# A change to a kernel

A Trainium2 kernel in raw Bass. Each change is traced through the code before it is run; then its result is given, and at the end why.

## The inputs

From the reference program:

~~~python
kernel_name = 'mk_cond_seq_d2_seqx_r2_79ede9'
~~~

The reference program's inputs, by name, type and shape:

~~~text
x: float32 [64, 128, 512]
cond_2048: float32 [64, 1024]
mask_BxSx1_fk1: float32 [64, 128, 1]
mask_BxS_ff1: float32 [64, 128]
L0_cond_ln_w: float32 [512]
L0_cond_ln_b: float32 [512]
L0_cond_Wq: float32 [512, 512]
L0_cond_bq: float32 [512]
L0_cond_Wk: float32 [512, 512]
L0_cond_bk: float32 [512]
L0_cond_Wv: float32 [512, 512]
L0_cond_bv: float32 [512]
L0_cond_W_emb: float32 [1024, 1024]
L0_cond_b_emb: float32 [1024]
L0_cond_ln2_w: float32 [512]
L0_cond_ln2_b: float32 [512]
L0_cond_W_out: float32 [512, 512]
L0_cond_b_out: float32 [512]
L1_cond_norm_w: float32 [512]
L1_cond_norm_b: float32 [512]
L1_cond_q_w: float32 [512, 512]
L1_cond_q_b: float32 [512]
L1_cond_k_w: float32 [512, 512]
L1_cond_k_b: float32 [512]
L1_cond_v_w: float32 [512, 512]
L1_cond_v_b: float32 [512]
L1_cond_emb_w: float32 [1024, 1024]
L1_cond_emb_b: float32 [1024]
L1_cond_sb_norm_w: float32 [512]
L1_cond_sb_norm_b: float32 [512]
L1_cond_out_w: float32 [512, 512]
L1_cond_out_b: float32 [512]
~~~

## The kernel

This version passes the check below. Parts that the changes do not touch are left out, as marked.

~~~python
from contextlib import ExitStack
from itertools import islice, zip_longest
import concourse.bass as bass
from concourse import mybir
F32 = mybir.dt.float32
F32R = mybir.dt.float32r
ALU = mybir.AluOpType
ACT = mybir.ActivationFunctionType
AX_X = mybir.AxisListType.X
P = 128
PAIR = 2
RING = 3
RB = 64
BIG = -1000000.0
EPS = 1e-5
ROW_MASK = 96
# ... lines 17 to 19 left out
def seq(per, pair, k):
    return pair * per + k
def f32(ap):
    return ap.bitcast(F32)
def build(nc, T, out):
    x_d, cond_d = T["x"], T["cond_2048"]
    B, S, D = x_d.shape
    TE = cond_d.shape[1]
    NP = B // PAIR
    C = D // P
    H0, H1 = 8, 16
    HC = H1 // C
    D0, D1 = D // H0, D // H1
    KE = TE // P
# ... lines 34 to 37 left out
    with root:
        def sem(name):
            return root.enter_context(nc.semaphore(name))
        def sb(ctx, name, shape, dt=F32):
            return ctx.enter_context(nc.sbuf_tensor(name, shape, dt))
        ps = [root.enter_context(nc.psum_tensor(f"bank{i}", [P, 512], F32)) for i in range(8)]
        w_hi = sb(root, "w_hi", [P, 4, C, D], F32R)
        w_lo = sb(root, "w_lo", [P, 4, C, D], F32R)
        ident = sb(root, "ident", [P, P])
        ones = sb(root, "ones", [RB, P], F32R)
        bias_rows = sb(root, "bias_rows", [RB, 3, D], F32R)
# ... lines 49 to 56 left out
        at = 0
# ... lines 58 to 71 left out
        raw1_in = [sem(f"raw1_in{n}") for n in range(4)]
        with ExitStack() as both:
            raw1 = [sb(both, f"raw1_{n}", [P, C, D]) for n in range(4)]
            with ExitStack() as ctx:
                key_bias = sb(ctx, "key_bias", [P, D], F32R)
                setup(nc, mats[0], T, sem, sb, ps, ident, ones, w_hi, w_lo, bias_rows, key_bias, half_gain,
                      half_shift, vec, vec_rows, n_vec, vcol, mask_col, mask_d, eps, neg_half, B, D, C, KE)
                layer0(nc, ctx, sem, sb, ps, x_d, x1_d, w_hi, w_lo, ident, ones, bias_rows, key_bias,
                       half_gain, half_shift, mask_col, mask_d, eps, neg_half,
                       [T[w] for w, _ in mats[1]], raw1, raw1_in, B, NP, D, C, H0, D0)
            second_weights(nc, mats[1], T, sem, sb, ps, w_hi, w_lo, raw1, raw1_in, bias_rows, qk_bias, vec,
                           vec_rows, vcol, D, C)
        with ExitStack() as ctx:
            layer1(nc, ctx, sem, sb, ps, x1_d, out, w_hi, w_lo, ident, ones, bias_rows, qk_bias,
# ... lines 86 to 90 left out
        last = nc.scalar.activation(w_hi[:, n, c, :], raw[n][:, c, :], ACT.Copy, scale=gain(c))
    return last
def low_part_of(nc, w_hi, w_lo, raw, n, C, gain):
    if gain is None:
        return nc.vector.tensor_tensor(w_lo[:, n], raw[n][:], f32(w_hi[:, n]), ALU.subtract)
    for c in range(C):
        last = nc.vector.scalar_tensor_tensor(w_lo[:, n, c, :], raw[n][:, c, :], gain(c), f32(w_hi[:, n, c, :]),
                                              ALU.mult, ALU.subtract)
    return last
def setup(nc, mats, T, sem, sb, ps, ident, ones, w_hi, w_lo, bias_rows, key_bias, half_gain, half_shift,
          vec, vec_rows, n_vec, vcol, mask_col, mask_d, eps, neg_half, B, D, C, KE):
# ... lines 102 to 108 stand in the diff
        cond = sb(ctx, "cond", [B, KE * P])
        cond_tanh = sb(ctx, "cond_tanh", [B, KE * P])
# ... lines 111 to 124 stand in the diff
        vec_ps, vec_ready = sem("vec_ps"), sem("vec_ready")
        mask_ps, mask_step, mask_out = sem("mask_ps"), sem("mask_step"), sem("mask_out")
        tanh_ready, cond_step = sem("tanh_ready"), sem("cond_step")
        cond_ps, cond_ready = sem("cond_ps"), sem("cond_ready")
        bias_ps, bias_step, split = sem("bias_ps0"), sem("bias_step0"), sem("split0")
        emb_ps, emb_step = sem("emb_ps"), sem("emb_step")
        BIAS_BANKS = (3, 6, 7)
        off = vec_rows["L0_cond_ln_b"][0]
        bias_to = [(bias_rows[0:1, 0, :], bias_rows[32:33, 0, :]), (key_bias[0:1, :], key_bias[32:33, :]),
                   (bias_rows[0:1, 1, :], bias_rows[32:33, 1, :]), (bias_rows[0:1, 2, :], bias_rows[32:33, 2, :])]
        def gain(n):
            return None if n == 3 else lambda c: vcol("L0_cond_ln_w", c)
        loads = [(cond[:], T["cond_2048"]),
                 (mask_in[:, 0, :], T["mask_BxSx1_fk1"].rearrange("b s o -> b (s o)")),
                 (mask_in[:, 1, :], T["mask_BxS_ff1"])]
        for name, (r, n) in vec_rows.items():
            loads.append((vec_in[r:r + n, :], T[name].rearrange("(c p) -> c p", p=P)))
        block = ctx.enter_context(nc.Block())
        @block.sync
        def _(sp):
            for dst, src in loads:
                sp.dma_start(dst, src).then_inc(small_in, 16)
            for n, (w, b) in enumerate(mats):
# ... lines 148 to 159 stand in the diff
                sp.dma_start(mask_d[:, n].rearrange("l b t -> b l t"), f32(part[:])).then_inc(mask_out, 16)
            sp.wait_ge(mask_out, 32)
        @block.gpsimd
        def _(pool):
            nc.gpsimd.memset(ident[:], 0.0).then_inc(zeroed, 1)
            pool.wait_ge(zeroed, 1)
            nc.gpsimd.affine_select(out=ident[:], in_=ident[:], compare_op=ALU.not_equal, fill=1.0, base=0,
# ... lines 167 to 169 left out
            nc.gpsimd.memset(f32(ones[:]), 1.0).then_inc(consts_ready, 1)
            nc.gpsimd.memset(f32(bias_rows[:]), 0.0).then_inc(cleared, 1)
# ... lines 172 to 176 left out
        def _(act):
# ... lines 178 to 181 left out
            act.wait_ge(mask_ps, 1)
            nc.scalar.activation(mask_col[:], ps[1][:, 0:2 * B].rearrange("p (l b) -> p l b", l=2), ACT.Copy)
            act.wait_ge(cond_ps, 1)
            nc.scalar.activation(cond_T[:], ps[2][:, 0:KE * B].rearrange("p (k b) -> p k b", k=KE),
                                 ACT.Copy, scale=0.5).then_inc(cond_ready, 1)
            act.wait_ge(vec_ready, 1)
            for n in range(4):
                act.wait_ge(raw_in[n], 16)
                high_part(nc, w_hi, raw, n, C, gain(n)).then_inc(split, 1)
        @block.vector
        def _(dve):
            dve.wait_ge(small_in, 16 * len(loads))
# ... lines 194 to 213 stand in the diff
                low_part_of(nc, w_hi, w_lo, raw, n, C, gain(n))
            dve.wait_ge(bias_loaded, 64)
            dve.wait_ge(cleared, 3)
            for n in range(3):
                dve.wait_ge(bias_ps, n + 1)
                last = nc.vector.tensor_tensor(bias_in[:, n, :], ps[BIAS_BANKS[n]][0:1, :], bias_in[:, n, :], ALU.add)
            last.then_inc(bias_step, 1)
            dve.wait_ge(bias_step, 1)
            for n, (hi, lo) in enumerate(bias_to):
                last = nc.vector.tensor_copy(hi, bias_in[:, n, :])
            last.then_inc(bias_step, 1)
            dve.wait_ge(bias_step, 2)
            for n, (hi, lo) in enumerate(bias_to):
                nc.vector.tensor_tensor(lo, bias_in[:, n, :], f32(hi), ALU.subtract)
# ... lines 228 to 234 stand in the diff
                    last = nc.vector.tensor_scalar(shift[:, n, c, :], ps[4 + n][:, (C + c) * B:(C + c + 1) * B],
                                                   vcol(be, C + c), None, ALU.add)
                last.then_inc(emb_step, 1)
                dve.wait_ge(emb_step, 3 * n + 1)
                for c in range(C):
                    nc.vector.tensor_scalar(half_gain[:, n, c, :], one_scale[:, n, c, :], vcol(gw, c), 0.5,
                                            ALU.mult, ALU.mult)
# ... lines 242 to 245 left out
                nc.vector.tensor_scalar(half_shift[:, n], shift[:, n], 0.5, None, ALU.mult).then_inc(emb_step, 1)
        @block.tensor
        def _(pe):
            pe.wait_ge(ident_ready, 1)
            pe.wait_ge(small_in, 16 * len(loads))
            nc.tensor.transpose(ps[0][:, 0:n_vec], vec_in[:], ident[0:n_vec, 0:n_vec]).then_inc(vec_ps, 1)
            for n in range(2):
                last = nc.tensor.transpose(ps[1][:, n * B:(n + 1) * B], mask_in[:, n, :], ident[0:B, 0:B])
            last.then_inc(mask_ps, 1)
            pe.wait_ge(cond_step, 1)
            for k in range(KE):
                last = nc.tensor.transpose(ps[2][:, k * B:(k + 1) * B], cond_tanh[:, k * P:(k + 1) * P],
                                           ident[0:B, 0:B])
            last.then_inc(cond_ps, 1)
            pe.wait_ge(vec_ready, 1)
            for n in range(3):
                pe.wait_ge(raw_in[n], 16)
                for c in range(C):
                    last = nc.tensor.matmul(ps[BIAS_BANKS[n]][0:1, :], vec[:, off + c:off + c + 1], raw[n][:, c, :],
# ... lines 265 to 276 stand in the diff
def second_weights(nc, mats, T, sem, sb, ps, w_hi, w_lo, raw, raw_in, bias_rows, qk_bias, vec, vec_rows, vcol, D, C):
    with ExitStack() as ctx:
        bias_in = sb(ctx, "bias_in1", [1, 2, D])
        bias_loaded = sem("bias_loaded1")
        bias_ps, bias_step, split = sem("bias_ps1"), sem("bias_step1"), sem("split1")
        off = vec_rows["L1_cond_norm_b"][0]
        def gain(n):
            return None if n == 3 else lambda c: vcol("L1_cond_norm_w", c)
        block = ctx.enter_context(nc.Block())
        @block.sync
        def _(sp):
            for n, (w, b) in enumerate(mats[2:]):
                sp.dma_start(bias_in[:, n, :], T[b].rearrange("(o d) -> o d", o=1)).then_inc(bias_loaded, 16)
        @block.tensor
        def _(pe):
            for n in range(3):
                pe.wait_ge(raw_in[n], 16)
# ... lines 294 to 298 left out
                else:
                    for c in range(C):
                        last = nc.tensor.matmul(ps[n][0:1, :], vec[:, off + c:off + c + 1], raw[n][:, c, :],
# ... lines 302 to 304 left out
        def _(act):
            for n in (1, 0, 2, 3):
                act.wait_ge(raw_in[n], 16)
# ... lines 308 to 321 stand in the diff
            dve.wait_ge(bias_step, 1)
            nc.vector.tensor_copy(bias_rows[0:1, 1:3, :], bias_in[:]).then_inc(bias_step, 1)
            dve.wait_ge(bias_step, 2)
            nc.vector.tensor_tensor(bias_rows[32:33, 1:3, :], bias_in[:], f32(bias_rows[0:1, 1:3, :]), ALU.subtract)
def project_rows(nc, w_hi, w_lo, m, a_hi, a_lo, b, bank, C, ones, bias):
    yield nc.tensor.matmul(bank[:, :], ones[:], bias, start=True, stop=False)
    for c in range(C):
        yield nc.tensor.matmul(bank[:, :], a_hi[:, c, b, :], w_hi[:, m, c, :], start=False, stop=False)
        yield nc.tensor.matmul(bank[:, :], a_lo[:, c, b, :], w_hi[:, m, c, :], start=False, stop=False)
        yield nc.tensor.matmul(bank[:, :], a_hi[:, c, b, :], w_lo[:, m, c, :], start=False, stop=(c == C - 1))
# ... lines 332 to 336 left out
        last = nc.tensor.matmul(dst, w_lo[:, m, c, fs], a_hi[:, c], start=False, stop=(c == C - 1))
    return last
def run(steps):
    last = None
    for last in steps:
        pass
    return last
def woven(one, other, n=None):
# ... lines 345 to 352 left out
def layer0(nc, ctx, sem, sb, ps, x_d, x1_d, w_hi, w_lo, ident, ones, bias_rows, key_bias,
           half_gain, half_shift, mask_col, mask_d, eps, neg_half, next_w, next_raw, next_in, B, NP, D, C, H, DH):
    Q, K, V, O = range(4)
    BQ, BV, BO = range(3)
# ... lines 357 to 359 left out
    xr = sb(ctx, "xr", [P, RING, PAIR, D])
    xn = sb(ctx, "xn", [P, PAIR, D])
    xT_hi = sb(ctx, "xT_hi", [P, C, PAIR, P], F32R)
    xT_lo = sb(ctx, "xT_lo", [P, C, PAIR, P], F32R)
    k_neg = sb(ctx, "k_neg", [P, C, PAIR])
    k_exp = sb(ctx, "k_exp", [P, C, PAIR, P])
    q_max = sb(ctx, "q_max", [P, PAIR, H])
    q_exp = sb(ctx, "q_exp", [P, PAIR, D])
    qT = sb(ctx, "qT", [P, PAIR, C, P])
    k_rows = sb(ctx, "k_rows", [P, PAIR, C, P])
# ... lines 370 to 377 left out
    h_hi = sb(ctx, "h_hi", [P, C, PAIR, P], F32R)
    h_lo = sb(ctx, "h_lo", [P, C, PAIR, P], F32R)
    x1 = sb(ctx, "x1", [P, PAIR, D])
    stats = sb(ctx, "stats", [P, PAIR, 6])
# ... lines 382 to 386 left out
    rstd = sb(ctx, "rstd", [P, PAIR])
# ... lines 388 to 391 left out
    seen = sb(ctx, "seen", [P, 1])
    s = {n: sem("l0_" + n) for n in (
# ... lines 394 to 399 left out
    def _(sp):
        sp.wait_ge(s["rows_preset"], 1)
        def load(pair, slot):
            sp.dma_start(xr[:, slot], x_d[bass.ds(pair * PAIR, PAIR)].rearrange("b t d -> t b d")).then_inc(s["x_in"], 16)
            for n, r in enumerate((64, 96)):
                sp.dma_start(f32(mask_rows[r:r + 1, slot, :]),
                             mask_d[0, n, bass.ds(pair * PAIR, PAIR)].rearrange("b t -> (b t)").unsqueeze(0))\
                    .then_inc(s["x_in"], 16)
        load(0, 0)
        load(1, 1)
        for w, dst, arrived in zip(next_w, next_raw, next_in):
            sp.dma_start(dst[:], w.rearrange("(c p) n -> p c n", p=P)).then_inc(arrived, 16)
        def store(prev):
            for b in range(PAIR):
                sp.wait_ge(s["x1"], seq(PAIR, prev, b + 1))
                sp.dma_start(x1_d[prev * PAIR + b], x1[:, b]).then_inc(s["stored"], 16)
            sp.wait_ge(s["stored"], seq(16 * PAIR, prev, 16 * PAIR))
        def body(i, first, more, last):
            if not first:
                store(i - 1)
            if more:
                sp.wait_ge(s["x_in"], seq(48, i, 96))
# ... lines 422 to 425 left out
    def _(pool):
        nc.gpsimd.memset(f32(mask_rows[:]), 1.0).then_inc(s["rows_preset"], 1)
        def inverse_root(n, var, e, to, var_eps_sem, rstd_sem, pair):
            nc.gpsimd.tensor_tensor(e[:], var[:, :, 1], eps[:], ALU.add).then_inc(var_eps_sem, 1)
# ... lines 430 to 436 left out
        def norm(pair):
            pool.wait_ge(s["var"], seq(1, pair, 1))
            inverse_root(1, mv, ve, rstd, s["var_eps"], s["rstd"], pair)
        def low_parts(prev):
            for b in range(PAIR):
                pool.wait_ge(s["h_hi"], seq(PAIR, prev, b + 1))
                nc.gpsimd.tensor_tensor(h_lo[:, :, b, :], hs[:, b], f32(h_hi[:, :, b, :]),
                                        ALU.subtract).then_inc(s["h_lo"], 1)
# ... lines 445 to 456 left out
    def _(dve):
        nc.vector.memset(v[:], 1.0)
        nc.vector.memset(att[:], 0.0).then_inc(s["preset"], 1)
        dve.wait_ge(s["preset"], 1)
        nc.vector.memset(att[0:64, :, :, P:P + 1], 1.0)
        nc.vector.memset(att[64:128, :, :, P + 1:P + 2], 1.0).then_inc(s["preset"], 1)
        def row_stats(pair, slot):
            dve.wait_ge(s["x_in"], seq(48, pair, 48) if not isinstance(pair, int) or pair > 0 else 96)
            for b in range(PAIR):
                nc.vector.bn_stats(stats[:, b], xr[:, slot, b]).then_inc(s["stats"], 1)
            dve.wait_ge(s["stats"], seq(PAIR, pair, PAIR))
# ... lines 468 to 470 left out
            last.then_inc(s["var"], 1)
        def norm(pair, slot):
            dve.wait_ge(s["rstd"], seq(1, pair, 1))
            for b in range(PAIR):
                nc.vector.tensor_scalar(xn[:, b], xr[:, slot, b], mv[:, b, 0:1], rstd[:, b:b + 1], ALU.subtract,
                                        ALU.mult).then_inc(s["xn"], 1)
        def x_low(pair, banks):
            for b in range(PAIR):
                dve.wait_ge(s["xT_hi"], seq(PAIR, pair, b + 1))
                nc.vector.tensor_tensor(xT_lo[:, :, b, :], banks[b][:, :].rearrange("p (c t) -> p c t", c=C),
                                        f32(xT_hi[:, :, b, :]), ALU.subtract).then_inc(s["xT_lo"], 1)
        def end_norm(prev):
            dve.wait_ge(s["y_rstd"], seq(1, prev, 1))
# ... lines 484 to 490 stand in the diff
                for c in range(C):
# ... lines 492 to 507 stand in the diff
                nc.vector.tensor_reduce(k_neg[:, 2 * j:2 * j + 2, :],
                                        ps[j][:, :].rearrange("p (c b t) -> p c b t", c=2, b=PAIR), AX_X, ALU.max,
                                        negate=True).then_inc(s["k_neg"], 1)
        def query_shift(i, b):
            q3 = ps[2 + b][:, :].rearrange("p (h d) -> p h d", h=H)
            dve.wait_ge(s["q_ps"], seq(PAIR, i, b + 1))
            nc.vector.reduce_max(q_max[:, b], q3, AX_X).then_inc(s["q_max"], 1)
            dve.wait_ge(s["q_max"], seq(PAIR, i, b + 1))
# ... lines 516 to 526 stand in the diff
                dve.wait_ge(s["att_ps"], seq(PAIR, i, b + 1))
                for j in range(2):
                    a = ps[banks[j]][:, 0:2 * DV].rearrange("p (c d) -> p c d", c=2)
# ... lines 530 to 569 left out
        def body(i, first, more, last):
            if not first:
                end_norm(i - 1)
            key_maxima(i)
# ... lines 574 to 595 stand in the diff
            for b in range(PAIR):
                act.wait_ge(s["xT_ps"], seq(PAIR, pair, b + 1))
                nc.scalar.activation(xT_hi[:, :, b, :], banks[b][:, :].rearrange("p (c t) -> p c t", c=C),
                                     ACT.Copy).then_inc(s["xT_hi"], 1)
        def key_exps(i):
            for j in range(2):
                act.wait_ge(s["k_neg"], seq(2, i, j + 1))
                for c in (2 * j, 2 * j + 1):
                    for b in range(PAIR):
                        at = (c - 2 * j) * PAIR * P + b * P
# ... lines 606 to 615 stand in the diff
                nc.scalar.activation(th[:, b], g[:, b], ACT.Tanh).then_inc(s["tanh"], 1)
        def h_high(prev):
            for b in range(PAIR):
                act.wait_ge(s["silu"], seq(PAIR, prev, b + 1))
                nc.scalar.activation(h_hi[:, :, b, :], hs[:, b], ACT.Copy).then_inc(s["h_hi"], 1)
# ... lines 621 to 624 left out
        def query_T(i):
            for b in range(PAIR):
                act.wait_ge(s["q_tr"], seq(PAIR, i, b + 1))
                nc.scalar.activation(qT[:, b], ps[(6, 4)[b]][:, :].rearrange("p (c t) -> p c t", c=C),
                                     ACT.Copy).then_inc(s["qT"], 1)
        act.wait_ge(s["preset"], 2)
        x_high(0, (ps[2], ps[3]))
        def body(i, first, more, last):
# ... lines 633 to 649 stand in the diff
    @block.tensor
    def _(pe):
        pe.wait_ge(s["preset"], 2)
        def x_transposed(pair):
            for b in range(PAIR):
                pe.wait_ge(s["xn"], seq(PAIR, pair, b + 1))
                for c in range(C):
                    last = nc.tensor.transpose(ps[2 + b][:, c * P:(c + 1) * P], xn[:, b, c * P:(c + 1) * P], ident[:])
                last.then_inc(s["xT_ps"], 1)
        def z_transposed(prev):
            for b in range(PAIR):
                pe.wait_ge(s["z"], seq(PAIR, prev, b + 1))
# ... lines 662 to 672 stand in the diff
            for f in range(C):
                dst = ps[f // 2][:, (f % 2) * PAIR * P:(f % 2 + 1) * PAIR * P]
                nc.tensor.matmul(dst, key_bias[:, f * P:(f + 1) * P], mask_rows[:, i % RING, :],
                                 start=True, stop=False)
                done = project_features(nc, w_hi, w_lo, K, f, xT_hi, xT_lo, dst, C, False)
                if f % 2:
                    done.then_inc(s["kT_ps"], 1)
# ... lines 680 to 707 stand in the diff
                    pe.wait_ge(s["x1"], seq(PAIR, i - 1, PAIR))
                pe.wait_ge(s["k_rows"], seq(PAIR, i, b + 1))
                pe.wait_ge(s["qT"], seq(PAIR, i, b + 1))
                for c in range(C):
# ... lines 712 to 721 stand in the diff
                                            att[:, b, c, :], start=True, stop=True)
# ... lines 723 to 729 stand in the diff
    BV, BO = 1, 2
    DV = DH + 1
    HB = 512 // P
    HY = H // 2
    xr = sb(ctx, "xr1", [P, RING, PAIR, D])
    xn = sb(ctx, "xn1", [P, PAIR, D])
    xT_hi = sb(ctx, "xT_hi1", [P, C, PAIR, P], F32R)
    xT_lo = sb(ctx, "xT_lo1", [P, C, PAIR, P], F32R)
# ... lines 738 to 740 left out
    stack = sb(ctx, "stack", [P, 2, HC, C, PAIR, P], F32R)
# ... lines 742 to 750 left out
    h_hi = sb(ctx, "h_hi1", [P, C, PAIR, P], F32R)
    h_lo = sb(ctx, "h_lo1", [P, C, PAIR, P], F32R)
    y_out = sb(ctx, "y_out", [P, PAIR, D])
    stats = sb(ctx, "stats1", [P, PAIR, 6])
# ... lines 755 to 759 left out
    rstd = sb(ctx, "rstd1", [P, PAIR])
    rstd_y = sb(ctx, "rstd_y1", [P, PAIR])
    gains = sb(ctx, "gains1", [P, 2, C, PAIR])
    mask_now = sb(ctx, "mask_now1", [P, PAIR])
    seen = sb(ctx, "seen1", [P, 1])
    s = {n: sem("l1_" + n) for n in (
        "preset", "x_in", "stats", "var", "var_eps", "rstd", "xn", "xT_ps", "xT_hi", "xT_lo", "masks",
        "qk_ps", "qk_hi", "qk_lo", "stack", "v_ps", "v", "s_ps", "top", "top_ps", "top_T",
        "shift0", "shift1", "w_ps", "prob", "y_ps", "p_sum", "y", "y_stats", "y_var", "y_var_eps", "y_rstd", "z",
        "z_ps", "gains", "g", "tanh", "silu", "h_hi", "h_lo", "o_ps", "out", "stored")}
    STACK_DMAS = HC * 3 + 1
    QK_BANKS = ((2, 3), (0, 1))
    W_BANKS = (4, 5, 6, 7)
# ... lines 773 to 776 left out
    O_BANKS = (4, 5)
    X_BANKS = (7, 6)
    T_BANKS = (7, 6)
# ... lines 780 to 790 stand in the diff
            sp.dma_start(f32(stack[ROW_MASK:ROW_MASK + 2, 1]).rearrange("r a c b t -> r (a c) (b t)"),
                         mask_d[1, :, bass.ds(i * PAIR, PAIR)].rearrange("r b t -> r (b t)").unsqueeze(1)
                         .broadcast_to([2, H, PAIR * P])).then_inc(s["stack"], 16)
            sp.wait_ge(s["qk_lo"], seq(2 * C, i, 2 * C))
            for a in range(HC):
                rows = slice(DH * a, DH * a + DH)
                for r, (q, k) in enumerate(((Q_HI, K_HI), (Q_LO, K_HI), (Q_HI, K_LO))):
                    sp.dma_start(f32(stack[DH * r:DH * r + DH, :, a]),
                                 f32(parts[rows, q:k + 1:k - q])).then_inc(s["stack"], 16)
        def shift(i, b):
            sp.wait_ge(s["top_T"], seq(PAIR, i, b + 1))
            sp.dma_start(f32(stack[ROW_SHIFT:ROW_SHIFT + 1, 0, :, :, b, :]).rearrange("o a c t -> o (a c) t"),
                         f32(top_T[:, b, :])).then_inc(s[f"shift{b}"], 16)
        def store(prev, b):
            sp.wait_ge(s["out"], seq(PAIR, prev + 1, b + 1))
            sp.dma_start(out[prev * PAIR + b], y_out[:, b]).then_inc(s["stored"], 16)
        def body(i, first, more, last):
# ... lines 808 to 812 left out
            if not first:
                store(i - 1, 1)
                sp.wait_ge(s["stored"], seq(16 * PAIR, i - 1, 16 * PAIR))
            if more:
                sp.wait_ge(s["x_in"], seq(16, i, 32))
                load(i + 2, (i + 2) % RING)
        bodies(sp, NP, body)
        store(NP - 1, 0)
        store(NP - 1, 1)
        sp.wait_ge(s["stored"], seq(16 * PAIR, NP - 1, 16 * PAIR))
    @block.gpsimd
    def _(pool):
        nc.gpsimd.memset(f32(stack[ROW_MASK:ROW_MASK + 3]), 1.0).then_inc(s["preset"], 1)
        def end_rstd(prev, b):
            pool.wait_ge(s["y_var"], seq(PAIR, prev, b + 1))
            nc.gpsimd.tensor_tensor(ve_y[:, b:b + 1], mv_y[:, b, 1:2], eps[:, 0:1], ALU.add).then_inc(s["y_var_eps"], 1)
            pool.wait_ge(s["y_var_eps"], seq(PAIR, prev, b + 1))
            nc.gpsimd.tensor_tensor(rstd_y[:, b:b + 1], ve_y[:, b:b + 1], neg_half[:, 0:1],
                                    ALU.pow).then_inc(s["y_rstd"], 1)
# ... lines 832 to 834 left out
        def norm(pair):
            pool.wait_ge(s["var"], seq(1, pair, 1))
            nc.gpsimd.tensor_tensor(ve[:], mv[:, :, 1], eps[:], ALU.add).then_inc(s["var_eps"], 1)
            pool.wait_ge(s["var_eps"], seq(1, pair, 1))
            nc.gpsimd.tensor_tensor(rstd[:], ve[:], neg_half[:], ALU.pow).then_inc(s["rstd"], 1)
        def low_part(prev, b):
            pool.wait_ge(s["h_hi"], seq(PAIR, prev, b + 1))
            nc.gpsimd.tensor_tensor(h_lo[:, :, b, :], hs[:, b], f32(h_hi[:, :, b, :]), ALU.subtract).then_inc(s["h_lo"], 1)
        norm(0)
        def body(i, first, more, last):
            if not last:
                norm(i + 1)
            if not first:
                end_rstd(i - 1, 0)
                end_gains(i - 1)
# ... lines 850 to 859 left out
    def _(dve):
        nc.vector.memset(v[:], 1.0).then_inc(s["preset"], 1)
        nc.vector.memset(seen[:], 0.0).then_inc(s["out"], PAIR)
        def row_stats(pair, slot):
            dve.wait_ge(s["x_in"], seq(16, pair, 16) if not isinstance(pair, int) or pair > 0 else 32)
            for b in range(PAIR):
                nc.vector.bn_stats(stats[:, b], xr[:, slot, b]).then_inc(s["stats"], 1)
            dve.wait_ge(s["stats"], seq(PAIR, pair, PAIR))
# ... lines 868 to 870 left out
            last.then_inc(s["var"], 1)
        def norm(pair, slot):
            dve.wait_ge(s["rstd"], seq(1, pair, 1))
            for b in range(PAIR):
                nc.vector.tensor_scalar(xn[:, b], xr[:, slot, b], mv[:, b, 0:1], rstd[:, b:b + 1], ALU.subtract,
                                        ALU.mult).then_inc(s["xn"], 1)
        def x_low(pair, b):
            dve.wait_ge(s["xT_hi"], seq(PAIR, pair, b + 1))
            nc.vector.tensor_tensor(xT_lo[:, :, b, :], ps[X_BANKS[b]][:, :].rearrange("p (c t) -> p c t", c=C),
                                    f32(xT_hi[:, :, b, :]), ALU.subtract).then_inc(s["xT_lo"], 1)
        def qk_low(i, n):
            for c in range(C):
                if c % 2 == 0:
                    dve.wait_ge(s["qk_hi"], seq(2 * C, i, (1 - n) * C + c + 2))
                at = (c % 2) * PAIR * P
                nc.vector.scalar_tensor_tensor(
                    parts[:, LO[n], c].rearrange("p b t -> p (b t)"), ps[QK_BANKS[n][c // 2]][:, at:at + PAIR * P],
                    qk_bias[:, n, c:c + 1], f32(parts[:, HI[n], c]).rearrange("p b t -> p (b t)"), ALU.add,
                    ALU.subtract).then_inc(s["qk_lo"], 1)
# ... lines 890 to 914 left out
        def end_norm(prev, b):
            dve.wait_ge(s["y_rstd"], seq(PAIR, prev, b + 1))
            nc.vector.tensor_scalar(z[:, b], z[:, b], mv_y[:, b, 0:1], rstd_y[:, b:b + 1], ALU.subtract,
                                    ALU.mult).then_inc(s["z"], 1)
        def end_silu(prev, b):
            dve.wait_ge(s["tanh"], seq(PAIR, prev, b + 1))
            nc.vector.scalar_tensor_tensor(hs[:, b], th[:, b], 1.0, g[:, b], ALU.add, ALU.mult).then_inc(s["silu"], 1)
        def end_add(prev, slot, b):
            if isinstance(prev, int) and prev > 0:
                dve.wait_ge(s["stored"], seq(16 * PAIR, prev - 1, 16 * PAIR))
            dve.wait_ge(s["o_ps"], seq(PAIR, prev, b + 1))
            nc.vector.tensor_tensor(y_out[:, b], ps[O_BANKS[b]][:, :], xr[:, slot, b], ALU.add).then_inc(s["out"], 1)
# ... lines 927 to 968 left out
    def _(act):
        def x_high(pair, b):
            act.wait_ge(s["xT_ps"], seq(PAIR, pair, b + 1))
            nc.scalar.activation(xT_hi[:, :, b, :], ps[X_BANKS[b]][:, :].rearrange("p (c t) -> p c t", c=C),
                                 ACT.Copy).then_inc(s["xT_hi"], 1)
        def qk_high(i, n, chunks):
            for c in chunks:
                if c % 2 == 0:
                    act.wait_ge(s["qk_ps"], seq(C, i, (1 - n) * 2 + c // 2 + 1))
                at = (c % 2) * PAIR * P
# ... lines 979 to 981 left out
        def exps(prev, b):
            for j in range(C):
                act.wait_ge(s["w_ps"], seq(PAIR * C, prev, b * C + j + 1))
                nc.scalar.activation(prob[:, b, HB * j:HB * j + HB, :],
                                     ps[W_BANKS[j]][:, :].rearrange("p (h t) -> p h t", h=HB),
                                     ACT.Exp).then_inc(s["prob"], 1)
# ... lines 988 to 1004 left out
        def h_high(prev, b):
            act.wait_ge(s["silu"], seq(PAIR, prev, b + 1))
            nc.scalar.activation(h_hi[:, :, b, :], hs[:, b], ACT.Copy).then_inc(s["h_hi"], 1)
# ... lines 1008 to 1014 stand in the diff
            nc.scalar.activation(mask_now[:], mask_col[:, 1, bass.ds(i * PAIR, PAIR)], ACT.Copy).then_inc(s["masks"], 1)
            qk_high(i, 1, (0, 1))
            if not first:
                exps(i - 1, 0)
            qk_high(i, 1, (2, 3))
            if not first:
# ... lines 1021 to 1026 stand in the diff
                tanh(i - 1, 0)
                h_high(i - 1, 0)
            values(i, 1, first)
            if not last:
                x_high(i + 1, 0)
# ... lines 1032 to 1044 left out
            gate(NP - 1, b)
            tanh(NP - 1, b)
        for b in range(PAIR):
# ... lines 1048 to 1054 stand in the diff
                pe.wait_ge(s["y"], seq(PAIR, pair - 2, PAIR))
            for c in range(C):
                last = nc.tensor.transpose(ps[X_BANKS[b]][:, c * P:(c + 1) * P], xn[:, b, c * P:(c + 1) * P], ident[:])
            last.then_inc(s["xT_ps"], 1)
        def z_transposed(prev, b):
            pe.wait_ge(s["z"], seq(PAIR, prev, b + 1))
            for c in range(C):
                last = nc.tensor.transpose(ps[Z_BANKS[b]][:, c * P:(c + 1) * P], z[:, b, c * P:(c + 1) * P], ident[:])
            last.then_inc(s["z_ps"], 1)
        def out_rows(prev, b):
            pe.wait_ge(s["h_lo"], seq(PAIR, prev, b + 1))
            done = None
            for done in project_rows(nc, w_hi, w_lo, O, h_hi, h_lo, b, ps[O_BANKS[b]], C, ones,
                                     bias_rows[:, BO, :]):
                yield
            done.then_inc(s["o_ps"], 1)
        def projected(i, n, chunks):
            for f in chunks:
                dst = ps[QK_BANKS[n][f // 2]][:, (f % 2) * PAIR * P:(f % 2 + 1) * PAIR * P]
                done = project_features(nc, w_hi, w_lo, n, f, xT_hi, xT_lo, dst, C, True)
                if f % 2:
                    done.then_inc(s["qk_ps"], 1)
        def value_rows(i, b):
            pe.wait_ge(s["qk_lo"], seq(2 * C, i, 2 * (b + 1)))
            done = None
# ... lines 1080 to 1082 left out
            done.then_inc(s["v_ps"], 1)
# ... lines 1084 to 1105 left out
        def scores(i, b, banks):
            if b == 0 and banks[0] == 0:
                pe.wait_ge(s["stack"], seq(16 * STACK_DMAS, i, 16 * STACK_DMAS))
# ... lines 1109 to 1120 left out
        def shift_row(i, b, last):
            pe.wait_ge(s["top"], seq(PAIR * C, i, C * (b + 1)))
            if not last:
                pe.wait_ge(s["xT_lo"], seq(PAIR, i + 1, b + 1))
            nc.tensor.transpose(ps[T_BANKS[b]][0:H, 0:P], top[:, b, :], ident[:]).then_inc(s["top_ps"], 1)
        x_transposed(0, 0, True)
        x_transposed(0, 1, True)
        def body(i, first, more, last):
            pe.wait_ge(s["xT_lo"], seq(PAIR, i, PAIR))
# ... lines 1130 to 1137 left out
            outputs1, values1 = () if first else mixed(i - 1, 1, 2), value_rows(i, 1)
            woven(outputs1, values1, 5)
            if not first:
# ... lines 1141 to 1146 stand in the diff
            run(scores(i, 0, (3,)))
            out0 = () if first else out_rows(i - 1, 0)
            run(islice(out0, 5))
            if not first:
                z_transposed(i - 1, 1)
# ... lines 1152 to 1188 left out
~~~

## The check

Each version is built for the chip and then run in the instruction-level simulator with its race detector on. The run must end, and the outputs must be finite and agree with the reference within bounds. A version can fail by a data race, a semaphore race, a deadlock, NaN or inf, wrong values, a read of memory that it has not written, or a refusal by the build. The simulator fills memory that was never written with NaN and refuses most reads of bytes that still belong to an earlier tile.

## Change 1, to the kernel above

~~~diff
--- before.py
+++ after.py
@@ -102,7 +102,6 @@
     with ExitStack() as ctx:
         vec_in = sb(ctx, "vec_in", [n_vec, P])
         mask_in = sb(ctx, "mask_in", [B, 2, P])
-        mask_term = sb(ctx, "mask_term", [B, 2, P])
         mask_top = sb(ctx, "mask_top", [B, 2])
         mask_hi = sb(ctx, "mask_hi", [B, 2, P], F32R)
         mask_lo = sb(ctx, "mask_lo", [B, 2, P], F32R)
@@ -111,14 +110,15 @@
         cond_T = sb(ctx, "cond_T", [P, KE, B])
         raw = [sb(ctx, f"raw0_{n}", [P, C, D]) for n in range(4)]
         bias_in = sb(ctx, "bias_in0", [1, 4, D])
-        EMB_RING = 2
-        w_emb = sb(ctx, "w_emb", [P, EMB_RING, KE, D])
+        EMB_RING, EMB_PARTS = 5, 8
+        DE = 2 * 2 * D // EMB_PARTS
+        w_emb = sb(ctx, "w_emb", [P, EMB_RING, KE, DE])
         one_scale = sb(ctx, "one_scale", [P, 2, C, B])
         shift = sb(ctx, "shift", [P, 2, C, B])
         small_in = sem("small_in")
         bias_loaded = sem("bias_loaded0")
         raw_in = [sem(f"raw_in0_{n}") for n in range(4)]
-        emb_in = [sem(f"emb_in{q}") for q in range(4)]
+        emb_in = [sem(f"emb_in{q}") for q in range(EMB_PARTS)]
         zeroed, cleared = sem("zeroed"), sem("cleared0")
         ident_ready = sem("ident_ready")
         consts_ready = sem("consts_ready")
@@ -148,12 +148,12 @@
                 sp.dma_start(raw[n][:], T[w].rearrange("(c p) n -> p c n", p=P)).then_inc(raw_in[n], 16)
             for n, (w, b) in enumerate(mats):
                 sp.dma_start(bias_in[:, n, :], T[b].rearrange("(o d) -> o d", o=1)).then_inc(bias_loaded, 16)
-            for q in range(4):
-                name = ("L0_cond_W_emb", "L1_cond_emb_w")[q // 2]
+            for q in range(EMB_PARTS):
+                name = ("L0_cond_W_emb", "L1_cond_emb_w")[q // 4]
                 if q >= EMB_RING:
                     sp.wait_ge(emb_ps, q - EMB_RING + 1)
                 sp.dma_start(w_emb[:, q % EMB_RING],
-                             T[name][:, (q % 2) * D:(q % 2 + 1) * D].rearrange("(k p) n -> p k n", p=P))\
+                             T[name][:, (q % 4) * DE:(q % 4 + 1) * DE].rearrange("(k p) n -> p k n", p=P))\
                     .then_inc(emb_in[q], 16)
             sp.wait_ge(mask_step, 6)
             for n, part in enumerate((mask_hi, mask_lo)):
@@ -194,20 +194,21 @@
             dve.wait_ge(tanh_ready, 1)
             nc.vector.scalar_tensor_tensor(cond_tanh[:], cond_tanh[:], 1.0, cond[:], ALU.add,
                                            ALU.mult).then_inc(cond_step, 1)
-            nc.vector.tensor_scalar(mask_term[:], mask_in[:], -1.0, 1.0, ALU.mult, ALU.add).then_inc(mask_step, 1)
+            dve.wait_ge(mask_ps, 1)
+            nc.vector.tensor_scalar(mask_in[:], mask_in[:], -1.0, 1.0, ALU.mult, ALU.add).then_inc(mask_step, 1)
             dve.wait_ge(mask_step, 1)
-            nc.vector.tensor_scalar(mask_term[:], mask_term[:], BIG, None, ALU.mult).then_inc(mask_step, 1)
+            nc.vector.tensor_scalar(mask_in[:], mask_in[:], BIG, None, ALU.mult).then_inc(mask_step, 1)
             dve.wait_ge(mask_step, 2)
-            nc.vector.reduce_max(mask_top[:], mask_term[:], AX_X).then_inc(mask_step, 1)
+            nc.vector.reduce_max(mask_top[:], mask_in[:], AX_X).then_inc(mask_step, 1)
             dve.wait_ge(mask_step, 3)
             for n in range(2):
-                last = nc.vector.tensor_scalar(mask_term[:, n, :], mask_term[:, n, :], mask_top[:, n:n + 1], None,
+                last = nc.vector.tensor_scalar(mask_in[:, n, :], mask_in[:, n, :], mask_top[:, n:n + 1], None,
                                                ALU.subtract)
             last.then_inc(mask_step, 1)
             dve.wait_ge(mask_step, 4)
-            nc.vector.tensor_copy(mask_hi[:], mask_term[:]).then_inc(mask_step, 1)
+            nc.vector.tensor_copy(mask_hi[:], mask_in[:]).then_inc(mask_step, 1)
             dve.wait_ge(mask_step, 5)
-            nc.vector.tensor_tensor(mask_lo[:], mask_term[:], f32(mask_hi[:]), ALU.subtract).then_inc(mask_step, 1)
+            nc.vector.tensor_tensor(mask_lo[:], mask_in[:], f32(mask_hi[:]), ALU.subtract).then_inc(mask_step, 1)
             dve.wait_ge(vec_ready, 1)
             for n in range(4):
                 dve.wait_ge(split, n + 1)
@@ -228,7 +229,7 @@
             for n, pre in enumerate((("L0_cond_b_emb", "L0_cond_ln2_w", "L0_cond_ln2_b"),
                                      ("L1_cond_emb_b", "L1_cond_sb_norm_w", "L1_cond_sb_norm_b"))):
                 be, gw, gb = pre
-                dve.wait_ge(emb_ps, 2 * n + 2)
+                dve.wait_ge(emb_ps, 4 * (n + 1))
                 for c in range(C):
                     nc.vector.tensor_scalar(one_scale[:, n, c, :], ps[4 + n][:, c * B:(c + 1) * B], vcol(be, c),
                                             1.0, ALU.add, ALU.add)
@@ -265,12 +266,12 @@
                                             start=(c == 0), stop=(c == C - 1))
                 last.then_inc(bias_ps, 1)
             pe.wait_ge(cond_ready, 1)
-            for q in range(4):
+            for q in range(EMB_PARTS):
                 pe.wait_ge(emb_in[q], 16)
-                for f in range(C):
-                    at = ((q % 2) * C + f) * B
+                for f in range(DE // P):
+                    at = ((q % 4) * (DE // P) + f) * B
                     for k in range(KE):
-                        last = nc.tensor.matmul(ps[4 + q // 2][:, at:at + B],
+                        last = nc.tensor.matmul(ps[4 + q // 4][:, at:at + B],
                                                 w_emb[:, q % EMB_RING, k, f * P:(f + 1) * P], cond_T[:, k, :],
                                                 start=(k == 0), stop=(k == KE - 1))
                 last.then_inc(emb_ps, 1)
@@ -308,14 +309,14 @@
                 high_part(nc, w_hi, raw, n, C, gain(n)).then_inc(split, 1)
         @block.vector
         def _(dve):
+            for k, n in enumerate((1, 0, 2, 3)):
+                dve.wait_ge(raw_in[n], 16)
+                dve.wait_ge(split, k + 1)
+                low_part_of(nc, w_hi, w_lo, raw, n, C, gain(n))
             for n in range(2):
                 dve.wait_ge(bias_ps, n + 1)
                 r = vec_rows[mats[n][1]][0]
                 nc.vector.tensor_tensor(qk_bias[:, n, :], ps[n][:, 0:C], vec[:, r:r + C], ALU.add)
-            for k, n in enumerate((1, 0, 2, 3)):
-                dve.wait_ge(raw_in[n], 16)
-                dve.wait_ge(split, k + 1)
-                low_part_of(nc, w_hi, w_lo, raw, n, C, gain(n))
             dve.wait_ge(bias_loaded, 32)
             dve.wait_ge(bias_ps, 3)
             nc.vector.tensor_tensor(bias_in[:, 0, :], ps[2][0:1, :], bias_in[:, 0, :], ALU.add).then_inc(bias_step, 1)
@@ -484,7 +485,7 @@
             for b in range(PAIR):
                 nc.vector.tensor_scalar(z[:, b], z[:, b], mv_y[:, b, 0:1], rstd_y[:, b:b + 1], ALU.subtract,
                                         ALU.mult).then_inc(s["z"], 1)
-        def end_gate(prev):
+        def end_gates(prev):
             dve.wait_ge(s["gains"], seq(1, prev, 1))
             for b in range(PAIR):
                 dve.wait_ge(s["z_ps"], seq(PAIR, prev, b + 1))
@@ -492,16 +493,16 @@
                     last = nc.vector.tensor_scalar(g[:, b, c, :], ps[6 + b][:, c * P:(c + 1) * P],
                                                    gains[:, 0, c, b:b + 1], gains[:, 1, c, b:b + 1], ALU.mult, ALU.add)
                 last.then_inc(s["g"], 1)
+        def end_silus(prev):
             for b in range(PAIR):
                 dve.wait_ge(s["tanh"], seq(PAIR, prev, b + 1))
                 nc.vector.scalar_tensor_tensor(hs[:, b], th[:, b], 1.0, g[:, b], ALU.add,
                                                ALU.mult).then_inc(s["silu"], 1)
-        def end_add(prev, slot):
-            if isinstance(prev, int) and prev > 0:
+        def end_add(prev, slot, b):
+            if isinstance(prev, int) and prev > 0 and b == 0:
                 dve.wait_ge(s["stored"], seq(16 * PAIR, prev - 1, 16 * PAIR))
-            for b in range(PAIR):
-                dve.wait_ge(s["o_ps"], seq(PAIR, prev, b + 1))
-                nc.vector.tensor_tensor(x1[:, b], ps[b][:, :], xr[:, slot, b], ALU.add).then_inc(s["x1"], 1)
+            dve.wait_ge(s["o_ps"], seq(PAIR, prev, b + 1))
+            nc.vector.tensor_tensor(x1[:, b], ps[b][:, :], xr[:, slot, b], ALU.add).then_inc(s["x1"], 1)
         def key_maxima(i):
             for j in range(2):
                 dve.wait_ge(s["kT_ps"], seq(2, i, j + 1))
@@ -516,11 +517,10 @@
             nc.vector.tensor_tensor(q_exp[:, b].rearrange("p (h d) -> p h d", h=H), q3,
                                     q_max[:, b].unsqueeze(2).broadcast_to([P, H, DH]),
                                     ALU.subtract).then_inc(s["q_less"], 1)
-        def attend(i):
-            for b in range(PAIR):
-                dve.wait_ge(s["k_tr"], seq(PAIR, i, b + 1))
-                nc.vector.tensor_copy(k_rows[:, b], ps[(7, 5)[b]][:, :].rearrange("p (c t) -> p c t", c=C))\
-                    .then_inc(s["k_rows"], 1)
+        def key_rows(i, b):
+            dve.wait_ge(s["k_tr"], seq(PAIR, i, b + 1))
+            nc.vector.tensor_copy(k_rows[:, b], ps[(7, 5)[b]][:, :].rearrange("p (c t) -> p c t", c=C))\
+                .then_inc(s["k_rows"], 1)
         def weights_of(i):
             for b in range(PAIR):
                 banks = ((0, 1), (6, 7))[b]
@@ -574,22 +574,26 @@
             if not last:
                 row_stats(i + 1, (i + 1) % RING)
             query_shift(i, 0)
+            if not first:
+                end_gates(i - 1)
             query_shift(i, 1)
             if not first:
-                end_gate(i - 1)
+                end_silus(i - 1)
             if not last:
                 norm(i + 1, (i + 1) % RING)
-            if not first:
-                end_add(i - 1, (i - 1) % RING)
-            attend(i)
-            if not last:
                 x_low(i + 1, (ps[2], ps[3]))
+            for b in range(PAIR):
+                if not first:
+                    end_add(i - 1, (i - 1) % RING, b)
+                key_rows(i, b)
             weights_of(i)
             outputs(i)
         bodies(dve, NP, body)
         end_norm(NP - 1)
-        end_gate(NP - 1)
-        end_add(NP - 1, (NP - 1) % RING)
+        end_gates(NP - 1)
+        end_silus(NP - 1)
+        for b in range(PAIR):
+            end_add(NP - 1, (NP - 1) % RING, b)
     @block.scalar
     def _(act):
         def x_high(pair, banks):
@@ -606,10 +610,9 @@
                         last = nc.scalar.activation(k_exp[:, c, b, :], ps[j][:, at:at + P], ACT.Exp,
                                                     bias=k_neg[:, c, b:b + 1])
                 last.then_inc(s["k_exp"], 1)
-        def query_exps(i):
-            for b in range(PAIR):
-                act.wait_ge(s["q_less"], seq(PAIR, i, b + 1))
-                nc.scalar.activation(q_exp[:, b], q_exp[:, b], ACT.Exp).then_inc(s["q_exp"], 1)
+        def query_exps(i, b):
+            act.wait_ge(s["q_less"], seq(PAIR, i, b + 1))
+            nc.scalar.activation(q_exp[:, b], q_exp[:, b], ACT.Exp).then_inc(s["q_exp"], 1)
         def tanhs(prev):
             for b in range(PAIR):
                 act.wait_ge(s["g"], seq(PAIR, prev, b + 1))
@@ -633,17 +636,18 @@
             nc.scalar.activation(mask_now[:], mask_col[:, 0, bass.ds(i * PAIR, PAIR)], ACT.Copy)\
                 .then_inc(s["masks"], 1)
             key_exps(i)
-            query_exps(i)
+            query_exps(i, 0)
             if not first:
                 tanhs(i - 1)
+            query_exps(i, 1)
             act.wait_ge(s["masks"], seq(1, i, 1))
             values(i, 0)
             if not first:
                 h_high(i - 1)
             values(i, 1)
+            if not last:
+                x_high(i + 1, (ps[2], ps[3]))
             query_T(i)
-            if not last:
-                x_high(i + 1, (ps[2], ps[3]))
         bodies(act, NP, body)
         tanhs(NP - 1)
         h_high(NP - 1)
@@ -662,11 +666,20 @@
                 for c in range(C):
                     last = nc.tensor.transpose(ps[6 + b][:, c * P:(c + 1) * P], z[:, b, c * P:(c + 1) * P], ident[:])
                 last.then_inc(s["z_ps"], 1)
-        def out_rows(prev):
-            for b in range(PAIR):
-                pe.wait_ge(s["h_lo"], seq(PAIR, prev, b + 1))
-                run(project_rows(nc, w_hi, w_lo, O, h_hi, h_lo, b, ps[b], C, ones,
-                                 bias_rows[:, BO, :])).then_inc(s["o_ps"], 1)
+        def out_rows(prev, b):
+            pe.wait_ge(s["h_lo"], seq(PAIR, prev, b + 1))
+            run(project_rows(nc, w_hi, w_lo, O, h_hi, h_lo, b, ps[b], C, ones,
+                             bias_rows[:, BO, :])).then_inc(s["o_ps"], 1)
+        def weights_turned(i, b):
+            pe.wait_ge(s["q_exp"], seq(PAIR, i, b + 1))
+            pe.wait_ge(s["v"], seq(PAIR, i, PAIR))
+            for c in range(C):
+                done = nc.tensor.transpose(ps[(6, 4)[b]][:, c * P:(c + 1) * P], q_exp[:, b, c * P:(c + 1) * P],
+                                           ident[:])
+            done.then_inc(s["q_tr"], 1)
+            for c in range(C):
+                done = nc.tensor.transpose(ps[(7, 5)[b]][:, c * P:(c + 1) * P], k_exp[:, c, b, :], ident[:])
+            done.then_inc(s["k_tr"], 1)
         x_transposed(0)
         def body(i, first, more, last):
             pe.wait_ge(s["xT_lo"], seq(PAIR, i, PAIR))
@@ -680,28 +693,21 @@
             if not first:
                 pe.wait_ge(s["y"], seq(PAIR, i - 1, PAIR))
             for b in range(PAIR):
+                if b == 1 and not first:
+                    z_transposed(i - 1)
                 run(project_rows(nc, w_hi, w_lo, Q, xT_hi, xT_lo, b, ps[2 + b], C, ones,
                                  bias_rows[:, BQ, :])).then_inc(s["q_ps"], 1)
-            if not first:
-                z_transposed(i - 1)
             for b in range(PAIR):
                 run(project_rows(nc, w_hi, w_lo, V, xT_hi, xT_lo, b, ps[4 + b], C, ones,
                                  bias_rows[:, BV, :])).then_inc(s["v_ps"], 1)
             pe.wait_ge(s["k_exp"], seq(2, i, 2))
-            if not first:
-                out_rows(i - 1)
-            for b in range(PAIR):
-                pe.wait_ge(s["q_exp"], seq(PAIR, i, b + 1))
-                pe.wait_ge(s["v"], seq(PAIR, i, b + 1 if b == 0 else PAIR))
-                for c in range(C):
-                    done = nc.tensor.transpose(ps[(6, 4)[b]][:, c * P:(c + 1) * P], q_exp[:, b, c * P:(c + 1) * P],
-                                               ident[:])
-                done.then_inc(s["q_tr"], 1)
-                for c in range(C):
-                    done = nc.tensor.transpose(ps[(7, 5)[b]][:, c * P:(c + 1) * P], k_exp[:, c, b, :], ident[:])
-                done.then_inc(s["k_tr"], 1)
-            if not last:
+            if not last:
+                pe.wait_ge(s["q_less"], seq(PAIR, i, PAIR))
                 x_transposed(i + 1)
+            for b in range(PAIR):
+                if not first:
+                    out_rows(i - 1, b)
+                weights_turned(i, b)
             for b in range(PAIR):
                 banks = ((0, 1), (6, 7))[b]
                 if b == 0 and not first:
@@ -712,10 +718,10 @@
                     done = nc.tensor.matmul(ps[banks[c // 2]][:, (c % 2) * DV:(c % 2 + 1) * DV], k_rows[:, b, c, :],
                                             v[:, b, c, :], start=True, stop=True)
                 done.then_inc(s["att_ps"], 1)
-            if not last:
-                pe.wait_ge(s["xT_lo"], seq(PAIR, i + 1, PAIR))
             for b in range(PAIR):
                 banks = ((4, 5), (2, 3))[b]
+                if b == 1 and not last:
+                    pe.wait_ge(s["xT_lo"], seq(PAIR, i + 1, PAIR))
                 pe.wait_ge(s["att"], seq(PAIR, i, b + 1))
                 for c in range(C):
                     done = nc.tensor.matmul(ps[banks[c // 2]][:, (c % 2) * DY:(c % 2 + 1) * DY], qT[:, b, c, :],
@@ -723,7 +729,8 @@
                 done.then_inc(s["y_ps"], 1)
         bodies(pe, NP, body)
         z_transposed(NP - 1)
-        out_rows(NP - 1)
+        for b in range(PAIR):
+            out_rows(NP - 1, b)
 def layer1(nc, ctx, sem, sb, ps, x1_d, out, w_hi, w_lo, ident, ones, bias_rows, qk_bias,
            half_gain, half_shift, mask_col, mask_d, eps, neg_half, B, NP, D, C, HC, H, DH):
     Q, K, V, O = range(4)
@@ -780,11 +787,11 @@
     block = ctx.enter_context(nc.Block())
     @block.sync
     def _(sp):
-        sp.wait_ge(s["preset"], 2)
         def load(pair, slot):
             sp.dma_start(xr[:, slot], x1_d[bass.ds(pair * PAIR, PAIR)].rearrange("b t d -> t b d")).then_inc(s["x_in"], 16)
         load(0, 0)
         load(1, 1)
+        sp.wait_ge(s["preset"], 2)
         def restack(i, first):
             if not first:
                 sp.wait_ge(s["w_ps"], seq(PAIR * C, i - 1, PAIR * C))
@@ -1008,7 +1015,6 @@
         def shift_out(i, b):
             act.wait_ge(s["top_ps"], seq(PAIR, i, b + 1))
             nc.scalar.activation(top_T[:, b, :], ps[T_BANKS[b]][0:H, 0:P], ACT.Copy).then_inc(s["top_T"], 1)
-        act.wait_ge(s["preset"], 2)
         x_high(0, 0)
         x_high(0, 1)
         def body(i, first, more, last):
@@ -1021,6 +1027,8 @@
                 exps(i - 1, 1)
             qk_high(i, 0, range(C))
             act.wait_ge(s["masks"], seq(1, i, 1))
+            if first:
+                act.wait_ge(s["preset"], 2)
             values(i, 0, first)
             if not first:
                 gate(i - 1, 0)
@@ -1048,7 +1056,6 @@
             h_high(NP - 1, b)
     @block.tensor
     def _(pe):
-        pe.wait_ge(s["preset"], 2)
         def x_transposed(pair, b, first):
             pe.wait_ge(s["xn"], seq(PAIR, pair, b + 1))
             if not first:
@@ -1141,6 +1148,8 @@
                 z_transposed(i - 1, 0)
             woven(outputs1, values1, 3)
             run(outputs1)
+            if first:
+                pe.wait_ge(s["preset"], 2)
             woven(values1, scores(i, 0, (0, 1, 2)))
             if not last:
                 x_transposed(i + 1, 0, first)
~~~

### Trace

1. Hunks in order.
- `mask_term` dropped; the mask chain runs in place in `mask_in` behind a new `dve.wait_ge(mask_ps, 1)`.
- `w_emb` becomes `[P, 5, KE, DE]`, `DE = 4*D//8`; eight `emb_in` semaphores; SP loop over 8 parts; DVE waits `emb_ps >= 4*(n+1)`; PE loop uses `q // 4`, `q % 4`.
- `second_weights`: the low parts move before the `qk_bias` adds (`ps[0]`, `ps[1]`).
- layer0 DVE: `end_gate` split into `end_gates` and `end_silus`; `end_add` and `key_rows` per `b`; `x_low` moved earlier.
- layer0 ACT: `query_exps` per `b`; `x_high` before `query_T`.
- layer0 PE: `z_transposed` between the two Q projections; `x_transposed(i + 1)` earlier, behind `q_less`; `out_rows` and `weights_turned` per `b`; `xT_lo` wait moved to `b == 1`.
- layer1: the `preset >= 2` waits on SP, ACT and PE move later.

2. Shapes. `project_rows` fills `bank[:, :]` of 512 columns, so D = 512, C = 4, KE = 16, DE = 256. `w_emb` was 2·16·512·4 = 65536 bytes a partition and is now 5·16·256·4 = 81920, 16384 more, less 1024 for `mask_term`. Printed tiles live in setup include `w_hi` + `w_lo` 65536, `raw1` 32768, `raw` 32768, `w_emb` 81920, `cond` + `cond_tanh` 16384, `bias_in` 8192, `bias_rows` 6144, `key_bias` 2048, `ident`, `ones`, `vec_in` 1536, three mask tiles 3072. The sum is 250368, above 224 KiB = 229376.

3. That count is tested against the passing code: the same sum with the old `w_emb` and `mask_term` is 250368 − 16384 + 1024 = 235008, also above 229376, yet that version builds. So step 2 has a term wrong. Recount: `w_hi` is `[P, 4, C, D]` = 4·4·512·4 = 32768, two of them 65536. `raw1` is four of 4·512·4 = 8192, 32768. The terms add as 65536 + 32768 + 32768 = 131072; + 81920 = 212992; + 16384 = 229376; + 8192 + 6144 + 2048 + 1536 + 3072 = 250368. The arithmetic holds, so the doubtful term is KE = 16, taken from the name `cond_2048` and not from a printed shape. The code bounds `KE * B <= 512` (`ps[2][:, 0:KE * B]`) and `2 * C * B <= 512`. With KE = 8 the new sum is 250368 − 40960 − 8192 = 201216 and the growth 7168; with KE = 4 it is 176640 and the growth 3072. Lines 49 to 56 are left out, so the total cannot be formed; space stays an open risk, largest if KE = 8, against about 208 KiB usable per the Trainium skill, "SBUF — State Buffer".

4. Embedding ring. Parts q = 0..4 load into slots 0..4 unguarded. q = 5 writes slot 0 after `emb_ps >= 1`, q = 7 writes slot 2 after `emb_ps >= 3`; the increment sits on the last matmul of part q − 5. Columns: q = 3 reads 768:1024, `at = (6 + f) * B`, chunks 6 and 7, equal to the old mapping of chunk index to column block. Groups in bank 4 follow one another, each complete before the next `start`, so cleared bits harm no open sum. DVE reads bank 4 after count 4 while PE writes bank 5, and bank 5 after 8.

5. Mask in place. Other readers of `mask_in`: the two PE transposes, ending in `last.then_inc(mask_ps, 1)`; the new wait covers them. PE reaches them after `ident_ready` and `small_in`, with no DVE dependency, so no cycle. ACT reads `ps[1]`, not `mask_in`.

6. `second_weights`. Both loops keep their own waits; ACT's `split` needs nothing from DVE.

7. layer0 cycle test, middle trip i. PE: K, Q0, `z_transposed` (needs `z`, from `end_norm`, first in DVE's body), Q1, V. DVE: `query_shift(i,0)` needs Q0, `end_gates` needs `z_ps`, `query_shift(i,1)` needs Q1, `end_silus` needs `tanh`. ACT: `query_exps(0)`, `tanhs` (needs `g`), `query_exps(1)`, `values(0)`, `h_high` (needs `silu`), `values(1)`, `x_high` (needs `xT_ps`), `query_T`. PE then `x_transposed(i+1)` needs `xn` from `norm`, after `end_silus`; `out_rows(0)` needs `h_lo`, from Pool after `h_high`. `x_low` needs `x_high`, which needs only `v_ps` and `xT_ps`. `end_add(b)` and `key_rows(b)` match PE's order `out_rows(b)`, `weights_turned(b)`. Pool's body order is left out (445 to 456). The printed waits form no cycle.

8. Banks 2, 3. Does the earlier `x_transposed(i+1)` overwrite Q before DVE reads it? `pe.wait_ge(s["q_less"], seq(PAIR, i, PAIR))` = 2i + 2 covers both subtractions. The final `y` write into (2, 3) at `b == 1` waits `xT_lo` 2(i+1) + 2. At `b == 0`, banks 4, 5 are released by `att`, which follows `qT` and `k_rows` for both rows on PE.

9. `xT_hi` and `xT_lo` rewrite. `x_high(i+1)` waits `xT_ps`, raised by transposes issued after the V matmuls; the Trainium skill, "TensorE: Matmul & The Clock Gate", states matmuls start and end in program order. `xn` is rewritten after `query_shift`, which follows last trip's transposes through `q_ps`.

10. Banks 6, 7. `z_transposed` stays behind `pe.wait_ge(s["y"], ...)`, as before, and `y` follows `weights_of(i−1)` through `att` and `y_ps`. Do `weights_turned(i,0)` writes overtake `end_gates` reads? On a middle trip `out_rows(i−1,0)` waits `h_lo`, which descends from `g[0]` only; `g[1]` (bank 7) is covered by `v >= 2i + 2`, since ACT's `values` follow `tanhs`, which waited `g` = both. Trip 0 has no gates. The stronger `v` wait also frees banks 4, 5.

11. Banks 0, 1. `out_rows` follows `k_exp >= 2i + 2`. Attention writes wait `x1` for both rows. `end_add(prev, slot, 1)` without the `stored` wait follows `b == 0`, which waited for both stores where `prev` is an int above 0; on the middle trips neither has that wait, as before the change. `end_add` now follows `x_low`, reads slot (i−1) % 3, and SP's `store` still waits `x1` before the next load. `q_exp[:, 1]` and `g` rewrites follow last trip's readers through `q_ps` and `z_ps`.

12. layer1 presets. Pool sets `stack[96:99]`, DVE sets `v`; `>= 2` needs both. SP's early loads touch `xr` only; `restack` follows the wait. ACT waits before `values(0, 0)`, the writer of `v`; earlier ACT work touches `xT_hi`, `mask_now`, `parts`. PE waits before `scores`; earlier, `woven(outputs1, values1, …)` with empty `outputs1` runs projections on PSUM. Lines 1130 to 1137 are left out. The early loads of `x1_d` rely on layer0's final stores, whose tail (422 to 425) is left out; the removed wait concerned presets only.

13. Weighing. No printed line gives a race or cycle. The riskiest new access is the early transpose into banks 2, 3, closed by the `q_less` wait; next the in-place mask, closed by `mask_ps`. The open risk is SBUF space from `w_emb`, which would be a build refusal. The forecast is a pass.

Verdict before the run: it passes the check (chance of passing: 71 in 100).

### Result

The version failed with a data race.

~~~text
RaceCondition: Serialization hazard (Pool instruction with Q7 core 0 writing SBUF partitions 96-111 then Pool instruction with Q7 core 6 writing SBUF partitions 96-111): the earlier instruction is Pool instruction #273 and engine Pool is only synchronized with Pool instructions through #272 when the current instruction issues; two Q7 cores both reading, or both writing, the same 16 SBUF partitions at the same time can corrupt data and hang the Pool engine (seen on trn2 hardware). Make the Pool engine wait for the earlier instruction's completion before it issues the current one.
Earlier instruction:
I-2364 :  PL Memset out=[dt.float32@stack_set+786432:[[8192, 3], [1, 8192]]] mode=Const constant=1065353216  update:S[l1_preset]++1
Current instruction:
I-2366 :  PL TensorTensor wait:S[l1_var]>=1 out=[dt.float32@ve1_set:[[2, 128], [1, 2]]] in=[dt.float32@mv1_set+1:[[4, 128], [2, 2]], dt.float32@eps_set:[[2, 128], [1, 2]]] op=AluOpType.add  update:S[l1_var_eps]++1
~~~

## Trying a fix

The message concerns Pool against itself. The layer1 Memset of `stack[ROW_MASK:ROW_MASK + 3]`, #273, starts at partition 96 (786432 / 8192), so core 0 serves partitions 96-111. The TensorTensor of `norm(0)` writes `ve` over 128 partitions, where core 6 serves them. It waits only `l1_var >= 1`.
Before the change, `var` followed `row_stats`, `x_in >= 32`, SP's loads and SP's `preset >= 2`, so it followed the Memset. Moving SP's wait below `load(0, 0)` and `load(1, 1)` cut that chain. Pool needs its own wait before `norm(0)`. Count 1 could come from DVE's memset of `v`; only 2 proves both. A wait on Pool keeps the early loads. In layer0, SP still waits `rows_preset` before its loads, so that chain stands.

~~~diff
--- before.py
+++ after.py
@@ -831,4 +831,5 @@
     def _(pool):
         nc.gpsimd.memset(f32(stack[ROW_MASK:ROW_MASK + 3]), 1.0).then_inc(s["preset"], 1)
+        pool.wait_ge(s["preset"], 2)
         def end_rstd(prev, b):
             pool.wait_ge(s["y_var"], seq(PAIR, prev, b + 1))
~~~

`preset` reaches 2 only after the Memset and DVE's first instruction complete, so `norm(0)` issues with #273 known to be complete. DVE's memset of `v` waits for nothing from Pool, so no cycle arises, and no buffer or increment is added. Later printed Pool work starts at partition 0, which keeps its cores aligned. The remaining risk is another layer1 order that the early loads removed and that this stop hid, perhaps in left-out lines. A pass is likely. Chance of passing: 89 in 100.

The patched version passed the check.

The pass confirms that the lost order was the fault; the patched version was not run on a chip. The patch cures it: Pool issues `norm(0)` only after its memset has completed, and the early loads stay. It gives up the overlap of that memset with the `ve` add.

## Why change 1 failed

The deciding rule comes from the message: two Q7 cores must not both read, or both write, the same 16 partitions at once, even in different tensors. The Trainium skill, "GPSIMD Engine Reference", states that consecutive Pool instructions are no barrier between cores. Before the change, SP's wait ahead of its loads protected these lines. On trn2 such an overlap has been seen to corrupt data and hang the engine, as the message says; whether the cores meet depends on timing.

The trace in hindsight. Step 12 went wrong at "the removed wait concerned presets only". Its "SP's early loads touch `xr` only" is true of the tiles they write, but does not settle the question. It checked which bytes the loads now ahead of the wait touch, and assumed the wait ordered nothing further down. It never followed the loads through `x_in`, `bn_stats` and `var` back to Pool, one of the two engines that raised `preset`.

Step 13's "No printed line gives a race or cycle" is therefore false. In step 8, banks 4 and 5 are freed by PE's own waits on `k_rows` and `qT` for both rows, not by `att`; the conclusion stands. Step 10's claim that `h_lo` "descends from `g[0]` only" is also false: ACT issues `h_high` after `tanhs`, which waits for `g` of both rows, so the `h_lo` wait covers bank 7 too; the conclusion there stands as well. Step 7's claim that `x_high` "needs only `v_ps` and `xT_ps`" leaves out the waits that stand ahead of it on ACT, among them `silu` in `h_high`; DVE raises `silu` before it reaches `x_low`, so no cycle follows. Step 2's `KE = 16` cannot be right, as step 3 found: with it even the version that builds would not fit. The sums of steps 2 and 3 recount correctly (250368, 235008, 201216, 176640). The space risk did not arise: the build was accepted, and the patched version keeps the larger `w_emb`.

To carry over. When a wait is moved or removed, follow the semaphore chain from that point back to the engine that raised the semaphore, since the chain may be the only thing ordering two of that engine's own instructions. On Pool, the cores are counted from the start partition of the operand. Where two instructions start at different partitions, so that different cores would both read or both write the same 16 partitions, check that a wait, direct or through a chain of semaphores, or an explicit drain has the first complete before the second issues, even where the tensors differ.
